# A change to a kernel

A Trainium2 kernel in raw Bass. Each change is traced through the code before it is run; then its result is given, and at the end why.

## The inputs

From the reference program:

~~~python
kernel_name = 'mk_macaron_d1_jaxref_r4_1d75a3'
_drawn_inputs = setup_inputs
def setup_inputs(seed: int=0):
    np.random.seed(seed)
    _w = jnp.asarray
    def _L0_attn_setup():
        import jax, jax.numpy as jnp
        import numpy as np
        EMB = 1024
        HEADS = 32
        SCALE = 4
        D = EMB // HEADS
        HKV = HEADS // SCALE
        B, S = (2, 512)
        key = jax.random.key(seed)
        ks = jax.random.split(key, 7)
        std = 0.02
        return {'x': jax.random.normal(ks[0], (B, S, EMB), jnp.float32), 'Wq': jax.random.normal(ks[1], (EMB, D, HEADS), jnp.float32) * std, 'bq': jnp.zeros((D, HEADS), jnp.float32), 'Wk': jax.random.normal(ks[2], (EMB, D, HKV), jnp.float32) * std, 'bk': jnp.zeros((D, HKV), jnp.float32), 'Wv': jax.random.normal(ks[3], (EMB, D, HKV), jnp.float32) * std, 'bv': jnp.zeros((D, HKV), jnp.float32)}
    _L0_attn_in = _L0_attn_setup()
    def _L0_ffn_setup():
        import jax, jax.numpy as jnp
        import numpy as np
        IN_F = 1024
        OUT_F = 1024
        N_CLUSTERS = 64
        THRESHOLD = 0.01
        TEMPERATURE = 0.1
        BATCH, SEQ = (4, 512)
        key = jax.random.key(seed)
        k1, k2, k3, k4, k5 = jax.random.split(key, 5)
        s = 1.0 / np.sqrt(IN_F)
        return {'input': jax.random.normal(k1, (BATCH, SEQ, IN_F), dtype=jnp.float32), 'weight': jax.random.normal(k2, (OUT_F, IN_F), dtype=jnp.float32) * s, 'bias': jax.random.uniform(k3, (OUT_F,), dtype=jnp.float32, minval=-s, maxval=s), 'centroids': jax.random.normal(k4, (N_CLUSTERS, IN_F), dtype=jnp.float32) * s, 'assignments': jax.random.randint(k5, (OUT_F,), 0, N_CLUSTERS, dtype=jnp.int32)}
    _L0_ffn_in = _L0_ffn_setup()
    _d = {'L0_attn_x': _L0_attn_in['x'], 'L0_attn_Wq': _L0_attn_in['Wq'], 'L0_attn_bq': _L0_attn_in['bq'], 'L0_attn_Wk': _L0_attn_in['Wk'], 'L0_attn_bk': _L0_attn_in['bk'], 'L0_attn_Wv': _L0_attn_in['Wv'], 'L0_attn_bv': _L0_attn_in['bv'], 'L0_ffn_weight': _L0_ffn_in['weight'], 'L0_ffn_bias': _L0_ffn_in['bias'], 'L0_ffn_centroids': _L0_ffn_in['centroids'], 'L0_ffn_assignments': _L0_ffn_in['assignments']}
    _x0 = _d['L0_attn_x']
    _d['L0_attn_x'] = jax.random.normal(jax.random.fold_in(jax.random.key(seed), 1), (4, 1024, 1024), dtype=_x0.dtype)
    del _x0
    return _d
def setup_inputs(seed=0):
    import zlib
    import numpy as np
    out = dict(_drawn_inputs(seed))
    spreads = {'L0_attn_bq': (0.0, 0.8), 'L0_attn_bk': (0.0, 0.8), 'L0_attn_bv': (0.0, 0.577)}
    factors = {'L0_ffn_bias': 4.42}
    for name, (base, spread) in spreads.items():
        noise = np.random.default_rng([zlib.crc32(name.encode()), seed]).standard_normal(out[name].shape)
        drawn = base * np.exp(spread * noise) if base else spread * noise
        out[name] = jnp.asarray(drawn.astype(out[name].dtype))
    for name, factor in factors.items():
        out[name] = (out[name] * factor).astype(out[name].dtype)
    return out
~~~

## The kernel

This version passes the check below. Parts that the changes do not touch are left out, as marked.

~~~python
import numpy as np
import concourse.bass as bass
from concourse import mybir
# ... lines 4 to 9 stand in the diff
AX = mybir.AxisListType
ds = bass.ds
P = 128
EMB = 1024
KB = EMB // P
HEADS = 32
SCALE = 4
D = EMB // HEADS
HKV = HEADS // SCALE
PROJ = 3 * HKV * D
NCL = 64
THRESHOLD = 0.01
INV_TEMPERATURE = 10.0
EPS = 1e-5
# ... lines 24 to 29 stand in the diff
    NT = x_d.shape[0]
    x2_d = nc.dram_tensor("x2_scratch", (NT, P, EMB), F32, kind="Internal").ap()
    qkv_d = nc.dram_tensor("qkv_scratch", (NT, 3 * HKV, P, D), F32, kind="Internal").ap()
    o_d = nc.dram_tensor("o_scratch", (NT, HKV, P, D), F32, kind="Internal").ap()
    ctx = ExitStack()
    with ctx:
        def sb(name, shape, dt=F32):
            return ctx.enter_context(nc.sbuf_tensor(name, shape, dt))
        def sem(name):
            return ctx.enter_context(nc.semaphore(name))
        w_hi, w_lo = sb("w_hi", [P, KB, EMB], F32R), sb("w_lo", [P, KB, EMB], F32R)
        proj_hi, proj_lo = sb("proj_hi", [P, KB, PROJ], F32R), sb("proj_lo", [P, KB, PROJ], F32R)
        cen = sb("cen", [P, KB, 2 * NCL], F32R)
        y_hi = [sb(f"y_hi{n}", [P, KB, P], F32R) for n in range(2)]
        y_lo = [sb(f"y_lo{n}", [P, KB, P], F32R) for n in range(2)]
        work = sb("work", [P, 15360])
        x_ring = work[:, 0:SLOTS * EMB].rearrange("p (s n) -> p s n", n=EMB)
        y_tok = [work[:, 5120:6144], work[:, 6144:7168]]
        probs = work[:, 7168:8192]
        probs_t = work[:, 8192:9216]
        v_diag = work[:, 9216:10240]
        q_diag = work[:, 10240:11264]
        qkv_tok = work[:, 11264:12032]
        k_diag = work[:, 12032:13056]
        v_head = work[:, 13056:13312]
        mask_half = work[:, 13312:14336]
        bias_half = work[:, 14336:15360]
        w_raw = probs
# ... lines 58 to 65 stand in the diff
        ffn_part = sb("ffn_part", [P, 2, HALF])
        o_head = sb("o_head", [P, HKV * D])
        o_tok = sb("o_tok", [P, HKV * D])
        ident = sb("ident", [P, P])
        ones = sb("ones", [P, P])
        minus_half = sb("minus_half", [P, 1])
# ... lines 72 to 79 stand in the diff
        var_eps = [sb(f"var_eps{n}", [P, 1]) for n in range(2)]
        minus_mean = [sb(f"minus_mean{n}", [P, 1]) for n in range(2)]
        norm = [sb(f"norm{n}", [P, 2]) for n in range(2)]
        norms = [sb(f"norms{n}", [P, NT, 2]) for n in range(2)]
        token_on = [sb(f"token_on{n}", [P, NT]) for n in range(2)]
# ... lines 85 to 92 stand in the diff
        row_max = sb("row_max", [P, HEADS])
        row_sum = sb("row_sum", [P, HEADS])
        row_inv = sb("row_inv", [P, HEADS])
        ps_t = ctx.enter_context(nc.psum_tensor("ps_t", [P, KB, P], F32))
# ... lines 97 to 102 stand in the diff
            if not isinstance(value, int) or value > 0:
                eng.wait_ge(semaphore, value)
        held = sem("held")
        def wait_alone(eng, semaphore, value):
            eng.wait_ge(semaphore, value)
            eng.sem_inc(held, 1)
        def product(pe, acc, hi, lo, w_h, w_l, cols):
            for k in range(KB):
                pe.matmul(acc, hi[:, k, :], w_h[:, k, cols], start=(k == 0), stop=False)
# ... lines 112 to 138 stand in the diff
            pool.wait_ge(step, t + 1)
# ... lines 140 to 146 stand in the diff
            return pair[:, 0:1], pair[:, 1:2]
        def normed(act, y, x, minus_mean_rstd, rstd):
            return act.activation(y, x, ACT.Identity, bias=minus_mean_rstd, scale=rstd)
        def cluster_max(dve, acc, step, t, acc_read, ready):
            dve.tensor_reduce(logit_c[:, :], acc.rearrange("p (s c) -> p c s", s=2), axis=AX.X,
                              op=ALU.add).then_inc(acc_read, 1)
            dve.wait_ge(acc_read, t + 1)
            dve.tensor_reduce(neg_max[:, :], logit_c[:, :], axis=AX.X, op=ALU.max, negate=True).then_inc(step, 1)
            dve.wait_ge(step, 4 * t + 1)
            dve.tensor_scalar_mul(exp_bias[:, :], neg_max[:, :], INV_TEMPERATURE).then_inc(ready, 1)
        def cluster_exp(act):
            return act.activation(exp_c[:, :], logit_c[:, :], ACT.Exp, bias=exp_bias[:, :],
                                  scale=INV_TEMPERATURE, accum_out=exp_sum[:, :])
        def cluster_probs(dve, n, step, t):
            dve.reciprocal(exp_inv[:, :], exp_sum[:, :]).then_inc(step, 1)
            dve.wait_ge(step, 4 * t + 2)
            dve.tensor_scalar(prob_c[:, :], exp_c[:, :], exp_inv[:, :], None, ALU.mult).then_inc(step, 1)
            dve.wait_ge(step, 4 * t + 3)
            dve.reduce_max(prob_max[:, :], prob_c[:, :], AX.X).then_inc(step, 1)
            dve.tensor_tensor(best[n][:, :], best[n][:, :], prob_c[:, :], ALU.max)
            dve.wait_ge(step, 4 * t + 4)
# ... lines 168 to 173 stand in the diff
        s_x_loaded = [sem(f"s_x_loaded{n}") for n in range(2)]
        s_step, s_var, s_power, s_norm = sem("s_step"), sem("s_var"), sem("s_power"), sem("s_norm")
        s_saved = sem("s_saved")
        s_y, s_t, s_hi, s_lo = sem("s_y"), sem("s_t"), sem("s_hi"), sem("s_lo")
# ... lines 178 to 201 stand in the diff
                            wait_alone(sp, s_x_loaded[n], (t - n) * 8)
                            sp.wait_ge(s_y, t - 3)
                        sp.dma_start(scan_slot(t), x_d[ds(t, 1)].rearrange("a p n -> (a p) n")
                                     ).then_inc(s_x_loaded[n], 16)
                def weights(k, srcs):
                    if not isinstance(k, int) or k > 0:
                        wait_alone(sp, q_summed, k)
                        wait_alone(sp, kv_moved, k)
# ... lines 210 to 216 stand in the diff
                    sp.dma_start(w_raw, W[ds(k * P, P), :]).then_inc(w_loaded, 16)
                    weights(k, [w[ds(k * P, P)].rearrange("p d h -> p (d h)") for w in (Wq, Wk, Wv)])
# ... lines 219 to 224 stand in the diff
                        sp.wait_ge(s_x_loaded[0], 16)
                sp.dma_start(w_raw, W[0:P, :]).then_inc(w_loaded, 16)
# ... lines 227 to 241 stand in the diff
                pool.memset(ones[:, :], 1.0)
                pool.memset(minus_half[:, :], -0.5)
                pool.memset(minus_one[:, :], -1.0)
                pool.iota(cluster_int[:, :], pattern=[[0, 1]], base=0, channel_multiplier=1).then_inc(const_set, 1)
                pool.wait_ge(ident_set, 1)
# ... lines 247 to 256 stand in the diff
                                       ALU.subtract).then_inc(proj_lo_set, 1)
                scan(pool, step, block)
            @block.scalar
# ... lines 260 to 293 stand in the diff
                dve.memset(best[0][:, :], 0.0)
                dve.memset(best[1][:, :], 0.0)
                dve.wait_ge(ident_set, 2)
# ... lines 297 to 332 stand in the diff
                pe.wait_ge(ident_set, 2)
                pe.wait_ge(cen_loaded, 16)
                for k in range(KB):
# ... lines 336 to 397 stand in the diff
        hi1, hi2, hi3 = sem("hi1"), sem("hi2"), sem("hi3")
# ... lines 399 to 405 stand in the diff
        q_loaded, k_loaded, v_loaded = sem("q_loaded"), sem("k_loaded"), sem("v_loaded")
        q_diag_ready, v_diag_ready = sem("q_diag_ready"), sem("v_diag_ready")
        scores_done, scores_read, exp_ready = sem("scores_done"), sem("scores_read"), sem("exp_ready")
        soft_step, probs_ready, heads_done = sem("soft_step"), sem("probs_ready"), sem("heads_done")
        o_ready, o_stored, o_loaded = sem("o_ready"), sem("o_stored"), sem("o_loaded")
        c_done, c_step, c_read, c_max, c_exp = sem("c_done"), sem("c_step"), sem("c_read"), sem("c_max"), sem("c_exp")
# ... lines 412 to 420 left out
        with nc.Block() as block:
            @block.sync
            def _(sp):
# ... lines 424 to 429 left out
                def step(i, ok):
# ... lines 431 to 454 left out
                    if ok(i - 2):
                        t = i - 2
                        sp.wait_ge(o_stored, 16 * t + 16)
                        wait(sp, x2_ready, t)
                        sp.dma_start(o_tok[:, :].rearrange("p (g d) -> p g d", g=HKV),
                                     o_d[ds(t, 1)].rearrange("a g k d -> (a k) g d")).then_inc(o_loaded, 16)
                    if ok(i - 1):
                        t = i - 1
                        sp.wait_ge(v_stored, 16 * t + 16)
                        v = qkv_d[ds(t, 1), 2 * HKV:3 * HKV]
# ... lines 465 to 479 stand in the diff
                def step(i, ok):
                    if ok(i + 1):
                        t = i + 1
                        act.wait_ge(x_loaded, 16 * t + 16)
                        wait(act, t2_done, i)
                        normed(act, y_tok[0], slot(t), *saved_norm(0, t)).then_inc(y1_ready, 1)
                    if ok(i - 2):
# ... lines 487 to 489 left out
                        for b in range(T4):
                            last = act.activation(q_diag.rearrange("p (j t d) -> p j t d", t=T4, d=D)[:, :, b, :],
                                                  q_head[:, :].rearrange("p (j d) -> p j d", d=D), ACT.Identity,
                                                  scale=own_t[:, b:b + 1])
# ... lines 494 to 514 left out
                    if ok(i - 2):
                        act.wait_ge(heads_done, i - 1)
                        wait(act, o_stored, 16 * (i - 2))
                        act.copy(o_head[:, :], ps_s[:, 0:HKV * D]).then_inc(o_ready, 1)
                        act.wait_ge(o_ready, i - 1)
                        act.dma_start(o_d[ds(i - 2, 1)].rearrange("a g (t r j) d -> r (a g t) (j d)", t=T4, r=R4),
                                      o_head[:, :]).then_inc(o_stored, 16)
# ... lines 522 to 527 stand in the diff
                def low_part(n, hi_sem, lo_sem, t):
                    dve.wait_ge(hi_sem, t + 1)
                    dve.tensor_tensor(y_lo[n][:, :, :], ps_t[:, :, :], y_hi[n][:, :, :].bitcast(F32),
                                      ALU.subtract).then_inc(lo_sem, 1)
# ... lines 532 to 545 left out
                def step(i, ok):
# ... lines 547 to 564 left out
                    if ok(i - 2):
# ... lines 566 to 568 left out
                        for b in range(T4):
                            last = dve.transpose(v_diag[32 * b:32 * b + 32, b:EMB:T4], v_head[32 * b:32 * b + 32, :])
# ... lines 571 to 575 left out
                    if ok(i - 2):
                        t = i - 2
                        groups = "p (c e) -> p c e"
                        wide = [P, HEADS, D]
# ... lines 580 to 607 left out
                    if ok(i - 1):
                        add_bias(i - 1, 1, slice(HALF, PROJ), v_stored)
                    if ok(i - 3):
                        dve.wait_ge(c_exp, i - 2)
# ... lines 612 to 617 stand in the diff
                def projection(t, cols):
                    pe.wait_ge(lo2, t + 1)
                    wait(pe, proj_read, 2 * t)
                    product(pe, ps_b[:, cols], y_hi[1], y_lo[1], proj_hi, proj_lo, cols).then_inc(proj_done, 1)
                def step(i, ok):
# ... lines 623 to 631 left out
                    if ok(i - 2):
# ... lines 633 to 637 left out
                        for j in range(J8):
                            last = pe.matmul(ps_s[:, j * P:(j + 1) * P], q_diag[:, j * P:(j + 1) * P],
# ... lines 640 to 660 left out
                    if ok(i - 2):
# ... lines 662 to 664 left out
                        for j in range(J8):
                            for r in range(R4):
                                c = prob_block(r, j)
                                last = pe.matmul(ps_s[32 * r:32 * r + 32, j * D:(j + 1) * D],
                                                 v_diag[:, (j * R4 + r) * 32:(j * R4 + r + 1) * 32],
                                                 probs_t[:, c:c + D], start=True, stop=True)
                        last.then_inc(heads_done, 1)
                    if ok(i):
                        pe.wait_ge(y2_ready, i + 1)
                        if ok(i + 1):
                            pe.wait_ge(lo1, i + 2)
# ... lines 676 to 683 stand in the diff
        def finish(eng, emit):
            for i in (-2, -1, 0, 1):
                emit(i, i % 2, lambda t: 0 <= t < NT)
            with eng.Fori(1, (NT - 2) // 2) as m:
# ... lines 688 to 691 left out
        with nc.Block() as block:
            @block.sync
            def _(sp):
                def load(t, n):
                    wait(sp, f_x_loaded[n], (t - n) * 8)
                    sp.dma_start(slot(t), x2_d[ds(t, 1)].rearrange("a p n -> (a p) n")).then_inc(f_x_loaded[n], 16)
                def step(i, par, ok):
                    if ok(i):
                        wait_alone(sp, f_step, 3 * i + 3)
                        wait(sp, f_out, 16 * i)
                        sp.dma_start(out_d[ds(i, 1)].rearrange("a p n -> (a p) n"), slot(i)).then_inc(f_out, 16)
                    if ok(i + 4):
                        if ok(i - 1):
                            sp.wait_ge(f_out, 16 * i)
                        load(i + 4, par)
                load(0, 0)
                load(1, 1)
                for i in (-2, -1):
                    step(i, i % 2, lambda t: 0 <= t < NT)
                step(0, 0, lambda t: 0 <= t < NT)
                step(1, 1, lambda t: 0 <= t < NT)
                with sp.Fori(1, (NT - 4) // 2) as m:
                    for u in range(2):
                        step(m * 2 + u, u, lambda t: True)
                for i in range(NT - 4, NT):
                    step(i, i % 2, lambda t: 0 <= t < NT)
                sp.wait_ge(f_out, 16 * NT)
            @block.vector
            def _(dve):
                def step(i, par, ok):
                    if ok(i + 1):
                        n = (par + 1) % 2
                        dve.wait_ge(f_hi, i + 2)
                        dve.tensor_tensor(y_lo[n][:, :, :], ps_t[:, :, :], y_hi[n][:, :, :].bitcast(F32),
                                          ALU.subtract).then_inc(f_lo, 1)
                    if ok(i):
                        dve.wait_ge(f_y, i + 1)
                        acc = (ps_a, ps_b)[par]
                        on = token_on[1][:, ds(i, 1)]
                        dve.scalar_tensor_tensor(slot(i), bias_half, on, slot(i), ALU.mult, ALU.add).then_inc(f_step, 1)
                        dve.wait_ge(f_step, 3 * i + 1)
                        for h in range(2):
                            cols = slice(h * HALF, (h + 1) * HALF)
                            dve.wait_ge(f_ffn, 2 * i + h + 1)
                            dve.scalar_tensor_tensor(ffn_part[:, h, :], acc[:, cols], on, mask_half[:, cols],
                                                     ALU.mult, ALU.mult).then_inc(f_read, 1)
# ... lines 738 to 743 stand in the diff
                def step(i, par, ok):
                    if ok(i + 1):
                        n = (par + 1) % 2
                        act.wait_ge(f_t, i + 2)
                        act.copy(y_hi[n][:, :, :], ps_t[:, :, :]).then_inc(f_hi, 1)
                    if ok(i + 2):
                        t = i + 2
# ... lines 751 to 756 stand in the diff
                def step(i, par, ok):
                    if ok(i + 1):
                        n = (par + 1) % 2
                        pe.wait_ge(f_y, i + 2)
                        wait(pe, f_lo, i + 1)
                        transposes(pe, y_tok[n]).then_inc(f_t, 1)
                    if ok(i):
                        pe.wait_ge(f_lo, i + 1)
                        wait(pe, f_read, 2 * (i - 1))
                        for h in range(2):
# ... lines 767 to 772 stand in the diff
def kernel(**inputs):
    import numpy as _np
# ... lines 775 to 788 left out
~~~

## The check

Each version is built for the chip and then run in the instruction-level simulator with its race detector on. The run must end, and the outputs must be finite and agree with the reference within bounds. A version can fail by a data race, a semaphore race, a deadlock, NaN or inf, wrong values, a read of memory that it has not written, or a refusal by the build. The simulator fills memory that was never written with NaN and refuses most reads of bytes that still belong to an earlier tile.

## Change 1, to the kernel above

~~~diff
--- before.py
+++ after.py
@@ -4,6 +4,7 @@
 from contextlib import ExitStack
 F32 = mybir.dt.float32
 F32R = mybir.dt.float32r
+BF16 = mybir.dt.bfloat16
 I32 = mybir.dt.int32
 ALU = mybir.AluOpType
 ACT = mybir.ActivationFunctionType
@@ -24,6 +25,7 @@
 T4, R4, J8 = 4, 4, 8
 SLOTS = 5
 HALF = 512
+GROUP = 4
 def macaron_kernel(nc, x_in, Wq, bq, Wk, bk, Wv, bv, W, ffn_bias, centroids, assignments, out):
     x_d = x_in.rearrange("b (n p) e -> (b n) p e", p=P)
     out_d = out.rearrange("b (n p) e -> (b n) p e", p=P)
@@ -58,8 +60,14 @@
         proj_raw = work[:, 8192:9728]
         proj_sum = qkv_tok
         cen_raw = work[0:NCL, 14336:15360]
-        assign_int = work[0:NCL, 7168:8192].bitcast(I32)
-        onehot = work[0:NCL, 8192:9216]
+        assign_int = work[0:NCL, 4096:5120].bitcast(I32)
+        assign = work[0:NCL, 13312:14336]
+        group_logit, group_exp = work[:, 12032:12288], work[:, 12288:12544]
+        group_best = work[:, 12544:12608]
+        group_max, group_sum, group_inv, group_top = (work[:, 12608 + GROUP * n:12608 + GROUP * (n + 1)]
+                                                      for n in range(4))
+        bias_raw = q_diag
+        cluster_on = mask_half[0:NCL, 0:P // 2].bitcast(BF16)
         proj_bias = sb("proj_bias", [P, PROJ])
         q_head = sb("q_head", [P, HKV * D])
         own_t = sb("own_t", [P, T4])
@@ -72,8 +80,7 @@
         minus_one = sb("minus_one", [P, 1])
         cluster_id = sb("cluster_id", [NCL, 1])
         cluster_int = sb("cluster_int", [NCL, 1], I32)
-        cluster_on = sb("cluster_on", [NCL, P])
-        hit = sb("hit", [P, NCL])
+        onehot = sb("onehot", [NCL, EMB], BF16)
         best = [sb(f"best{n}", [P, NCL]) for n in range(2)]
         bn = [sb(f"bn{n}", [P, 2, 6]) for n in range(2)]
         moments = [sb(f"moments{n}", [P, 2]) for n in range(2)]
@@ -85,8 +92,9 @@
         neg_max = sb("neg_max", [P, 1])
         exp_bias = sb("exp_bias", [P, 1])
         logit_c = sb("logit_c", [P, NCL])
+        hit = logit_c
         exp_c = sb("exp_c", [P, NCL])
-        prob_c = sb("prob_c", [P, NCL])
+        prob_c = exp_c
         exp_sum = sb("exp_sum", [P, 1])
         exp_inv = sb("exp_inv", [P, 1])
         prob_max = sb("prob_max", [P, 1])
@@ -97,6 +105,9 @@
         ps_a = ctx.enter_context(nc.psum_tensor("ps_a", [P, 2 * HALF], F32))
         ps_b = ctx.enter_context(nc.psum_tensor("ps_b", [P, 2 * HALF], F32))
         ps_s = ctx.enter_context(nc.psum_tensor("ps_s", [P, 2 * HALF], F32))
+        scan_ps = [ps_t[:, :, :], ps_s[:, :].rearrange("p (k n) -> p k n", n=P)]
+        weight_ps = ps_b[:, :].rearrange("p (k n) -> p k n", n=P)
+        group_ps = ps_a[:, 0:GROUP * 2 * NCL]
         def slot(t):
             return x_ring[:, ds(t % SLOTS, 1), :].rearrange("p a n -> p (a n)")
         def wait(eng, semaphore, value):
@@ -112,27 +123,28 @@
                 pe.matmul(acc, hi[:, k, :], w_l[:, k, cols], start=False, stop=False)
                 last = pe.matmul(acc, lo[:, k, :], w_h[:, k, cols], start=False, stop=(k == KB - 1))
             return last
-        def transposes(pe, src):
+        def transposes(pe, src, dst=None):
+            dst = ps_t if dst is None else dst
             for k in range(KB):
-                last = pe.transpose(ps_t[:, k, :], src[:, k * P:(k + 1) * P], ident[:, :])
+                last = pe.transpose(dst[:, k, :], src[:, k * P:(k + 1) * P], ident[:, :])
             return last
         def clusters(pe, acc, hi, lo):
             for k in range(KB):
                 pe.matmul(acc, hi[:, k, :], cen[:, k, :], start=(k == 0), stop=False)
                 last = pe.matmul(acc[:, 0:NCL], lo[:, k, :], cen[:, k, 0:NCL], start=False, stop=(k == KB - 1))
             return last
-        def layer_norm_stats(dve, x, n, step, t, var_ready, norm_ready):
+        def layer_norm_stats(dve, x, n, step, t, var_ready, norm_ready, sets=1):
             dve.bn_stats(bn[n][:, 0, :], x[:, 0:HALF])
             dve.bn_stats(bn[n][:, 1, :], x[:, HALF:EMB]).then_inc(step, 1)
-            wait(dve, norm_ready, t)
+            wait(dve, norm_ready, t + 1 - sets)
             wait_alone(dve, step, 2 * t + 1)
             dve.bn_aggr(moments[n][:, :], bn[n][:, :, :]).then_inc(step, 1)
             dve.wait_ge(step, 2 * t + 2)
             dve.tensor_scalar_add(var_eps[n][:, :], moments[n][:, 1:2], EPS).then_inc(var_ready, 1)
-        def layer_norm_factors(pool, n, t, var_ready, step, norm_ready, used, saved):
-            wait(pool, used, t)
+        def layer_norm_factors(pool, n, t, var_ready, step, norm_ready, used, saved, keep=None, sets=1):
+            wait(pool, used, t + 1 - sets)
             if saved is not None:
-                wait(pool, saved, t)
+                wait(pool, saved, t + 1 - sets)
             pool.wait_ge(var_ready, t + 1)
             pool.tensor_tensor(minus_mean[n][:, :], moments[n][:, 0:1], minus_one[:, :], ALU.mult)
             pool.tensor_tensor(norm[n][:, 1:2], var_eps[n][:, :], minus_half[:, :], ALU.pow).then_inc(step, 1)
@@ -140,7 +152,7 @@
             pool.tensor_tensor(norm[n][:, 0:1], minus_mean[n][:, :], norm[n][:, 1:2], ALU.mult).then_inc(norm_ready, 1)
             if saved is not None:
                 wait_alone(pool, norm_ready, t + 1)
-                pool.tensor_copy(norms[n][:, ds(t, 1), :].rearrange("p a b -> p (a b)"),
+                pool.tensor_copy(keep[:, ds(t, 1), :].rearrange("p a b -> p (a b)"),
                                  norm[n][:, :]).then_inc(saved, 1)
         def saved_norm(n, t):
             pair = norms[n][:, ds(t, 1), :].rearrange("p a b -> p (a b)")
@@ -168,6 +180,8 @@
             dve.tensor_scalar(token_on[n][:, ds(t, 1)], prob_max[:, :], THRESHOLD, None, ALU.is_gt)
         const_set, ident_set, cen_loaded = sem("const_set"), sem("ident_set"), sem("cen_loaded")
         cen_t, cen_hi, cen_lo = sem("cen_t"), sem("cen_hi"), sem("cen_lo")
+        assign_loaded, assign_set, onehot_set, bias_loaded = (sem("assign_loaded"), sem("assign_set"),
+                                                              sem("onehot_set"), sem("bias_loaded"))
         w_loaded, wt_done, wt_hi, wt_lo = sem("w_loaded"), sem("wt_done"), sem("wt_hi"), sem("wt_lo")
         raw_loaded, q_summed, kv_moved = sem("raw_loaded"), sem("q_summed"), sem("kv_moved")
         proj_hi_set, proj_lo_set = sem("proj_hi_set"), sem("proj_lo_set")
@@ -178,24 +192,29 @@
         s_c, s_cstep, s_cread, s_cmax, s_cexp = (sem("s_c"), sem("s_cstep"), sem("s_cread"), sem("s_cmax"),
                                                  sem("s_cexp"))
         HD = HKV * D
-        def scan(eng, step, block):
+        def scan(eng, step, block, group=None):
             def within(t):
                 return 0 <= t < NT
-            for i in (-1, 0, 1, 2):
-                step(i, i % 2, within, 0)
-            block(0, 2)
+            for i in (-2, -1, 0, 1):
+                step(i, i % 2, within, (i - 1) % GROUP, 0)
+            block(0)
             with eng.Fori(0, KB - 1) as m:
-                for u in range(4):
-                    step(m * 4 + (3 + u), (3 + u) % 2, lambda t: True, m + 1 if u == 0 else 0)
-                block(m + 1, m * 4 + 6)
-            for i in (NT - 1, NT):
-                step(i, i % 2, within, KB if i == NT - 1 else 0)
+                for u in range(GROUP):
+                    step(m * GROUP + (2 + u), u % 2, lambda t: True, (1 + u) % GROUP, m + (1 + u) // GROUP)
+                    if group is not None:
+                        group(m, u)
+                block(m + 1)
+            for i in (NT - 2, NT - 1, NT):
+                step(i, i % 2, within, (i - 1) % GROUP, NT // GROUP - 1)
+            if group is not None:
+                for u in (2, 3):
+                    group(NT // GROUP - 1, u)
         def scan_slot(t):
             return x_ring[:, ds(t % 4, 1), :].rearrange("p a n -> p (a n)")
         with nc.Block() as block:
             @block.sync
             def _(sp):
-                def step(i, par, ok, blocks=0):
+                def step(i, par, ok):
                     if ok(i + 4):
                         t, n = i + 4, par
                         if not isinstance(t, int) or t >= 4:
@@ -210,7 +229,7 @@
                     wait(sp, raw_loaded, 48 * k)
                     for src, a, b in zip(srcs, (0, EMB, EMB + HD), (EMB, EMB + HD, EMB + 2 * HD)):
                         sp.dma_start(proj_raw[:, a:b], src).then_inc(raw_loaded, 16)
-                def block(k, i):
+                def block(k):
                     k = k + 1
                     wait_alone(sp, wt_done, k)
                     wait(sp, w_loaded, 16 * k)
@@ -219,6 +238,7 @@
                 def within(t):
                     return 0 <= t < NT
                 sp.dma_start(cen_raw, centroids).then_inc(cen_loaded, 16)
+                sp.dma_start(assign_int, assignments.partition_broadcast(NCL)).then_inc(assign_loaded, 16)
                 for t in range(3):
                     sp.dma_start(scan_slot(t), x_d[t]).then_inc(s_x_loaded[t % 2], 16)
                     if t == 1:
@@ -227,15 +247,17 @@
                 weights(0, [w[0:P].rearrange("p d h -> p (d h)") for w in (Wq, Wk, Wv)])
                 sp.wait_ge(s_x_loaded[1], 16)
                 sp.dma_start(scan_slot(3), x_d[3]).then_inc(s_x_loaded[1], 16)
-                for i in (0, 1, 2):
+                for i in (0, 1):
                     step(i, i % 2, within)
-                block(0, 2)
+                block(0)
                 with sp.Fori(0, KB - 2) as m:
-                    for u in range(4):
-                        step(m * 4 + (3 + u), (3 + u) % 2, lambda t: True)
-                    block(m + 1, m * 4 + 6)
-                step(NT - 5, (NT - 5) % 2, within)
+                    for u in range(GROUP):
+                        step(m * GROUP + (2 + u), u % 2, lambda t: True)
+                    block(m + 1)
+                for i in (NT - 6, NT - 5):
+                    step(i, i % 2, within)
                 weights(KB, [b.rearrange("d h -> (d h)").partition_broadcast(P) for b in (bq, bk, bv)])
+                sp.dma_start(bias_raw, ffn_bias.partition_broadcast(P)).then_inc(bias_loaded, 16)
             @block.gpsimd
             def _(pool):
                 pool.memset(ident[:, :], 0.0).then_inc(ident_set, 1)
@@ -247,10 +269,10 @@
                 pool.affine_select(out=ident[:, :], in_=ident[:, :], compare_op=ALU.not_equal, fill=1.0, base=0,
                                    pattern=[[-1, P]], channel_multiplier=1).then_inc(ident_set, 1)
                 pool.wait_ge(const_set, 1)
-                def step(i, par, ok, blocks):
-                    if ok(i + 1):
-                        layer_norm_factors(pool, 0, i + 1, s_var, s_power, s_norm, s_y, s_saved)
-                def block(k, i):
+                def step(i, par, ok, q, g):
+                    if ok(i + 2):
+                        layer_norm_factors(pool, par, i + 2, s_var, s_power, s_norm, s_y, s_saved, norms[0], 2)
+                def block(k):
                     pool.wait_ge(proj_hi_set, k + 1)
                     pool.tensor_tensor(proj_lo[:, ds(k, 1), :].rearrange("p a n -> p (a n)"), proj_sum,
                                        proj_hi[:, ds(k, 1), :].rearrange("p a n -> p (a n)").bitcast(F32),
@@ -260,34 +282,35 @@
             def _(act):
                 act.wait_ge(cen_t, 1)
                 act.copy(cen[:, :, 0:NCL], ps_t[:, :, 0:NCL]).then_inc(cen_hi, 1)
-                def step(i, par, ok, blocks):
+                def step(i, par, ok, q, g):
                     if ok(i):
                         act.wait_ge(s_t, i + 1)
                         wait(act, s_c, i - 1)
-                        act.copy(y_hi[par][:, :, :], ps_t[:, :, :]).then_inc(s_hi, 1)
+                        act.copy(y_hi[par][:, :, :], scan_ps[par]).then_inc(s_hi, 1)
                     if ok(i + 1):
                         t, n = i + 1, (par + 1) % 2
                         act.wait_ge(s_norm, t + 1)
                         wait(act, s_t, t - 1)
-                        normed(act, y_tok[n], scan_slot(t), norm[0][:, 0:1], norm[0][:, 1:2]).then_inc(s_y, 1)
-                    if ok(i - 1):
-                        act.wait_ge(s_cmax, i)
-                        cluster_exp(act).then_inc(s_cexp, 1)
+                        normed(act, y_tok[n], scan_slot(t), norm[n][:, 0:1], norm[n][:, 1:2]).then_inc(s_y, 1)
+                def group(g, u):
+                    if u == 3:
+                        act.wait_ge(s_cmax, g + 1)
+                        act.activation(group_exp, group_logit, ACT.Exp, scale=INV_TEMPERATURE).then_inc(s_cexp, 1)
                 def move_kv(k, dst):
                     act.wait_ge(raw_loaded, 48 * k + 48)
                     for a, b in ((EMB, HD), (EMB + HD, 2 * HD)):
                         moved = act.copy(dst[:, b:b + HD].rearrange("p (g d) -> p d g", g=HKV),
                                          proj_raw[:, a:a + HD].rearrange("p (d g) -> p d g", g=HKV))
                     moved.then_inc(kv_moved, 1)
-                def block(k, i):
+                def block(k):
                     act.wait_ge(wt_done, k + 1)
-                    act.copy(w_hi[:, :, ds(k * P, P)], ps_t[:, :, :]).then_inc(wt_hi, 1)
+                    act.copy(w_hi[:, :, ds(k * P, P)], weight_ps).then_inc(wt_hi, 1)
                     wait(act, proj_lo_set, k)
                     move_kv(k, proj_sum)
                     act.wait_ge(q_summed, k + 1)
                     act.wait_ge(kv_moved, k + 1)
                     act.copy(proj_hi[:, ds(k, 1), :].rearrange("p a n -> p (a n)"), proj_sum).then_inc(proj_hi_set, 1)
-                scan(act, step, block)
+                scan(act, step, block, group)
                 move_kv(KB, proj_bias)
             @block.vector
             def _(dve):
@@ -297,36 +320,64 @@
                 dve.reduce_sum(own_t[:, :], ident[:, :].rearrange("p (c t) -> p t c", t=T4), AX.X)
                 dve.wait_ge(const_set, 1)
                 dve.tensor_copy(cluster_id[:, :], cluster_int[:, :])
+                dve.wait_ge(assign_loaded, 16)
+                dve.tensor_copy(assign, assign_int).then_inc(assign_set, 1)
+                dve.wait_ge(assign_set, 1)
+                dve.tensor_scalar(onehot[:, :], assign, cluster_id[:, :], None, ALU.is_equal).then_inc(onehot_set, 1)
                 dve.wait_ge(cen_hi, 1)
                 dve.tensor_tensor(cen[:, :, NCL:2 * NCL], ps_t[:, :, 0:NCL], cen[:, :, 0:NCL].bitcast(F32),
                                   ALU.subtract).then_inc(cen_lo, 1)
-                def step(i, par, ok, blocks):
-                    if ok(i + 1):
-                        t, n = i + 1, (par + 1) % 2
-                        dve.wait_ge(s_x_loaded[n], (t - n) * 8 + 16)
-                        layer_norm_stats(dve, scan_slot(t), 0, s_step, t, s_var, s_norm)
+                def step(i, par, ok, q, g):
+                    if ok(i + 2):
+                        t = i + 2
+                        dve.wait_ge(s_x_loaded[par], (t - par) * 8 + 16)
+                        layer_norm_stats(dve, scan_slot(t), par, s_step, t, s_var, s_norm, 2)
                     if ok(i):
                         dve.wait_ge(s_hi, i + 1)
-                        dve.tensor_tensor(y_lo[par][:, :, :], ps_t[:, :, :], y_hi[par][:, :, :].bitcast(F32),
+                        dve.tensor_tensor(y_lo[par][:, :, :], scan_ps[par], y_hi[par][:, :, :].bitcast(F32),
                                           ALU.subtract).then_inc(s_lo, 1)
-                    if ok(i - 1):
-                        t, n = i - 1, (par + 1) % 2
-                        dve.wait_ge(s_c, t + 1)
-                        cluster_max(dve, (ps_a, ps_b)[n][:, 0:2 * NCL], s_cstep, t, s_cread, s_cmax)
-                        dve.wait_ge(s_cexp, t + 1)
-                        cluster_probs(dve, 0, s_cstep, t)
+                def group(g, u):
+                    by_tile = "p (t c) -> p t c"
+                    wide = [P, GROUP, NCL]
+                    if u == 2:
+                        dve.wait_ge(s_c, g * GROUP + GROUP)
+                        dve.tensor_reduce(group_logit, group_ps.rearrange("p (t s c) -> p t c s", s=2, c=NCL),
+                                          axis=AX.X, op=ALU.add).then_inc(s_cread, 1)
+                        dve.wait_ge(s_cread, g + 1)
+                        dve.tensor_reduce(group_max, group_logit.rearrange(by_tile, c=NCL), axis=AX.X,
+                                          op=ALU.max).then_inc(s_cstep, 1)
+                        dve.wait_ge(s_cstep, g * 6 + 1)
+                        dve.tensor_tensor(group_logit.rearrange(by_tile, c=NCL),
+                                          group_logit.rearrange(by_tile, c=NCL),
+                                          group_max.unsqueeze(2).to_broadcast(wide), ALU.subtract).then_inc(s_cmax, 1)
+                    if u == 3:
+                        dve.wait_ge(s_cexp, g + 1)
+                        dve.reduce_sum(group_sum, group_exp.rearrange(by_tile, c=NCL), AX.X).then_inc(s_cstep, 1)
+                        dve.wait_ge(s_cstep, g * 6 + 2)
+                        dve.reciprocal(group_inv, group_sum).then_inc(s_cstep, 1)
+                        dve.wait_ge(s_cstep, g * 6 + 3)
+                        dve.tensor_tensor(group_exp.rearrange(by_tile, c=NCL), group_exp.rearrange(by_tile, c=NCL),
+                                          group_inv.unsqueeze(2).to_broadcast(wide), ALU.mult).then_inc(s_cstep, 1)
+                        dve.wait_ge(s_cstep, g * 6 + 4)
+                        dve.reduce_max(group_top, group_exp.rearrange(by_tile, c=NCL), AX.X).then_inc(s_cstep, 1)
+                        dve.reduce_max(group_best, group_exp.rearrange("p (t c) -> p c t", c=NCL),
+                                       AX.X).then_inc(s_cstep, 1)
+                        dve.wait_ge(s_cstep, g * 6 + 5)
+                        dve.tensor_scalar(token_on[0][:, ds(g * GROUP, GROUP)], group_top, THRESHOLD, None, ALU.is_gt)
+                        dve.wait_ge(s_cstep, g * 6 + 6)
+                        dve.tensor_tensor(best[0][:, :], best[0][:, :], group_best, ALU.max)
                 def sum_q(k, dst):
                     dve.wait_ge(raw_loaded, 48 * k + 48)
                     dve.tensor_reduce(dst[:, 0:HD].rearrange("p (g d) -> p g d", g=HKV),
                                       proj_raw[:, 0:EMB].rearrange("p (d g r) -> p g d r", g=HKV, r=SCALE),
                                       axis=AX.X, op=ALU.add).then_inc(q_summed, 1)
-                def block(k, i):
+                def block(k):
                     wait(dve, proj_lo_set, k)
                     sum_q(k, proj_sum)
                     dve.wait_ge(wt_hi, k + 1)
-                    dve.tensor_tensor(w_lo[:, :, ds(k * P, P)], ps_t[:, :, :], w_hi[:, :, ds(k * P, P)].bitcast(F32),
+                    dve.tensor_tensor(w_lo[:, :, ds(k * P, P)], weight_ps, w_hi[:, :, ds(k * P, P)].bitcast(F32),
                                       ALU.subtract).then_inc(wt_lo, 1)
-                scan(dve, step, block)
+                scan(dve, step, block, group)
                 sum_q(KB, proj_bias)
             @block.tensor
             def _(pe):
@@ -336,62 +387,43 @@
                     last = pe.transpose(ps_t[:, k, 0:NCL], cen_raw[:, k * P:(k + 1) * P], ident[0:NCL, 0:NCL])
                 last.then_inc(cen_t, 1)
                 pe.wait_ge(cen_lo, 1)
-                def step(i, par, ok, blocks):
+                def step(i, par, ok, q, g):
                     if ok(i):
                         pe.wait_ge(s_y, i + 1)
-                        wait(pe, s_lo, i)
-                        wait(pe, wt_lo, blocks)
-                        transposes(pe, y_tok[par]).then_inc(s_t, 1)
+                        wait(pe, s_lo, i - 1)
+                        transposes(pe, y_tok[par], scan_ps[par]).then_inc(s_t, 1)
                     if ok(i - 1):
                         t, n = i - 1, (par + 1) % 2
                         pe.wait_ge(s_lo, t + 1)
-                        wait(pe, s_cread, t - 1)
-                        clusters(pe, (ps_a, ps_b)[n][:, 0:2 * NCL], y_hi[n], y_lo[n]).then_inc(s_c, 1)
-                def block(k, i):
+                        if q == 0:
+                            wait(pe, s_cread, g)
+                        clusters(pe, group_ps[:, q * 2 * NCL:(q + 1) * 2 * NCL], y_hi[n], y_lo[n]).then_inc(s_c, 1)
+                def block(k):
                     pe.wait_ge(w_loaded, 16 * k + 16)
-                    pe.wait_ge(s_lo, i + 1)
-                    transposes(pe, w_raw).then_inc(wt_done, 1)
+                    wait(pe, wt_lo, k)
+                    transposes(pe, w_raw, weight_ps).then_inc(wt_done, 1)
                 scan(pe, step, block)
-        def select(n):
-            m_bias, m_assign = sem(f"m_bias{n}"), sem(f"m_assign{n}")
-            m_hit, m_count, m_on, m_step = (sem(f"m_hit{n}"), sem(f"m_count{n}"), sem(f"m_on{n}"),
-                                            sem(f"m_step{n}"))
-            m_rows, m_mask = sem(f"m_rows{n}"), sem(f"m_mask{n}")
-            with nc.Block() as block:
-                @block.sync
-                def _(sp):
-                    sp.dma_start(assign_int, assignments.partition_broadcast(NCL)).then_inc(m_assign, 16)
-                    sp.dma_start(bias_half, ffn_bias.partition_broadcast(P)).then_inc(m_bias, 16)
-                @block.gpsimd
-                def _(pool):
-                    if n == 0:
-                        pool.memset(v_diag, 0.0)
-                        pool.memset(k_diag, 0.0)
-                @block.vector
-                def _(dve):
-                    dve.tensor_scalar(hit[:, :], best[n][:, :], THRESHOLD, None, ALU.is_gt).then_inc(m_hit, 1)
-                    dve.wait_ge(m_assign, 16)
-                    dve.tensor_copy(onehot, assign_int).then_inc(m_step, 1)
-                    dve.wait_ge(m_step, 1)
-                    dve.tensor_scalar(onehot, onehot, cluster_id[:, :], None, ALU.is_equal).then_inc(m_step, 1)
-                    dve.wait_ge(m_count, 1)
-                    dve.tensor_scalar(cluster_on[:, :], ps_b[0:NCL, 0:P], 1.0, 0.5, ALU.min, ALU.mult).then_inc(m_on, 1)
-                    dve.wait_ge(m_rows, 1)
-                    dve.tensor_copy(mask_half, ps_a[:, :]).then_inc(m_mask, 1)
-                    dve.wait_ge(m_mask, 1)
-                    dve.wait_ge(m_bias, 16)
-                    dve.tensor_tensor(bias_half, bias_half, mask_half, ALU.mult)
-                @block.tensor
-                def _(pe):
-                    pe.wait_ge(m_hit, 1)
-                    pe.matmul(ps_b[0:NCL, 0:P], hit[:, :], ones[:, :], start=True, stop=True).then_inc(m_count, 1)
-                    pe.wait_ge(m_on, 1)
-                    pe.wait_ge(m_step, 2)
-                    for h in range(2):
-                        last = pe.matmul(ps_a[:, h * HALF:(h + 1) * HALF], cluster_on[:, :],
-                                         onehot[:, h * HALF:(h + 1) * HALF], start=True, stop=True)
-                    last.then_inc(m_rows, 1)
-        select(0)
+        m_hit, m_count, m_on = sem("m_hit"), sem("m_count"), sem("m_on")
+        m_rows, m_mask, m_bias = sem("m_rows"), sem("m_mask"), sem("m_bias")
+        def select_vector(dve, n):
+            dve.tensor_scalar(hit[:, :], best[n][:, :], THRESHOLD, None, ALU.is_gt).then_inc(m_hit, 1)
+            dve.wait_ge(m_count, n + 1)
+            dve.tensor_scalar(cluster_on, ps_s[0:NCL, 0:P], 1.0, 0.5, ALU.min, ALU.mult).then_inc(m_on, 1)
+            dve.wait_ge(bias_loaded, 16 * n + 16)
+            dve.wait_ge(m_mask, n + 1)
+            dve.tensor_tensor(bias_half, bias_raw, mask_half, ALU.mult).then_inc(m_bias, 1)
+            dve.wait_ge(m_bias, n + 1)
+        def select_tensor(pe, n):
+            pe.wait_ge(m_hit, n + 1)
+            pe.matmul(ps_s[0:NCL, 0:P], hit[:, :], ones[:, :], start=True, stop=True).then_inc(m_count, 1)
+            pe.wait_ge(m_on, n + 1)
+            for h in range(2):
+                last = pe.matmul(ps_s[:, h * HALF:(h + 1) * HALF], cluster_on,
+                                 onehot[:, h * HALF:(h + 1) * HALF], start=True, stop=True)
+            last.then_inc(m_rows, 1)
+        def select_scalar(act, n):
+            act.wait_ge(m_rows, n + 1)
+            act.copy(mask_half, ps_s[:, :]).then_inc(m_mask, 1)
         x_loaded, x2_ready, x2_stored = sem("x_loaded"), sem("x2_ready"), sem("x2_stored")
         y1_ready, y2_ready, y3_ready = sem("y1_ready"), sem("y2_ready"), sem("y3_ready")
         t1_done, t2_done, t3_done = sem("t1_done"), sem("t2_done"), sem("t3_done")
@@ -399,7 +431,7 @@
         lo1, lo2, lo3 = sem("lo1"), sem("lo2"), sem("lo3")
         ffn_done, ffn_read, x1_step = sem("ffn_done"), sem("ffn_read"), sem("x1_step")
         ln2_step, var2, power2, norm2 = sem("ln2_step"), sem("var2"), sem("power2"), sem("norm2")
-        saved3 = sem("saved3")
+        saved3, zeroed = sem("saved3"), sem("zeroed")
         ln3_step, var3, power3, norm3 = sem("ln3_step"), sem("var3"), sem("power3"), sem("norm3")
         proj_done, proj_read, qk_stored, v_stored = (sem("proj_done"), sem("proj_read"), sem("qk_stored"),
                                                      sem("v_stored"))
@@ -465,15 +497,21 @@
                         wait(sp, v_diag_ready, t)
                         sp.dma_start(v_head, v.rearrange("a g (n j) e -> (a n) g (j e)", j=J8)).then_inc(v_loaded, 16)
                 load(0)
+                sp.wait_ge(zeroed, 1)
                 main(sp, step)
+                sp.wait_ge(scores_done, NT)
+                sp.dma_start(bias_raw, ffn_bias.partition_broadcast(P)).then_inc(bias_loaded, 16)
                 sp.wait_ge(x2_stored, 16 * NT)
             @block.gpsimd
             def _(pool):
                 def step(i, ok):
                     if ok(i - 3):
-                        layer_norm_factors(pool, 1, i - 3, var3, power3, norm3, y3_ready, saved3)
+                        layer_norm_factors(pool, 1, i - 3, var3, power3, norm3, y3_ready, saved3,
+                                           norms[1])
                     if ok(i):
                         layer_norm_factors(pool, 0, i, var2, power2, norm2, y2_ready, None)
+                pool.memset(v_diag, 0.0)
+                pool.memset(k_diag, 0.0).then_inc(zeroed, 1)
                 main(pool, step)
             @block.scalar
             def _(act):
@@ -522,6 +560,7 @@
                     if ok(i):
                         act.wait_ge(t2_done, i + 1)
                         act.copy(y_hi[1][:, :, :], ps_t[:, :, :]).then_inc(hi2, 1)
+                select_scalar(act, 0)
                 main(act, step)
             @block.vector
             def _(dve):
@@ -612,6 +651,8 @@
                         cluster_probs(dve, 1, c_step, i - 3)
                     if ok(i):
                         low_part(1, hi2, lo2, i)
+                select_vector(dve, 0)
+                dve.wait_ge(zeroed, 1)
                 main(dve, step)
             @block.tensor
             def _(pe):
@@ -676,8 +717,8 @@
                         else:
                             pe.wait_ge(lo3, i - 2)
                         transposes(pe, y_tok[0]).then_inc(t2_done, 1)
+                select_tensor(pe, 0)
                 main(pe, step)
-        select(1)
         f_x_loaded = [sem(f"f_x_loaded{n}") for n in range(2)]
         f_y, f_t, f_hi, f_lo = sem("f_y"), sem("f_t"), sem("f_hi"), sem("f_lo")
         f_ffn, f_read, f_step, f_out = sem("f_ffn"), sem("f_read"), sem("f_step"), sem("f_out")
@@ -738,6 +779,7 @@
                             dve.wait_ge(f_read, 2 * i + h + 1)
                             dve.tensor_tensor(slot(i)[:, cols], slot(i)[:, cols], ffn_part[:, h, :],
                                               ALU.add).then_inc(f_step, 1)
+                select_vector(dve, 1)
                 finish(dve, step)
             @block.scalar
             def _(act):
@@ -751,6 +793,7 @@
                         act.wait_ge(f_x_loaded[par], (t - par) * 8 + 16)
                         wait(act, f_t, i + 1)
                         normed(act, y_tok[par], slot(t), *saved_norm(1, t)).then_inc(f_y, 1)
+                select_scalar(act, 1)
                 finish(act, step)
             @block.tensor
             def _(pe):
@@ -767,6 +810,7 @@
                             cols = slice(h * HALF, (h + 1) * HALF)
                             product(pe, (ps_a, ps_b)[par][:, cols], y_hi[par], y_lo[par], w_hi, w_lo,
                                     cols).then_inc(f_ffn, 1)
+                select_tensor(pe, 1)
                 finish(pe, step)
 _INS = ["L0_attn_x", "L0_attn_Wq", "L0_attn_bq", "L0_attn_Wk", "L0_attn_bk", "L0_attn_Wv", "L0_attn_bv",
         "L0_ffn_weight", "L0_ffn_bias", "L0_ffn_centroids", "L0_ffn_assignments"]
~~~

### Trace

1. Diff in order.
- `BF16` and `GROUP = 4` are added.
- `assign_int` moves to work 4096:5120, `assign` to 13312:14336. The `group_*` views lie in 12032:12624, `bias_raw` is `q_diag` (10240:11264), and `cluster_on` is a bf16 view of `mask_half`.
- `onehot` becomes its own bf16 tensor; `hit` aliases `logit_c`, `prob_c` aliases `exp_c`.
- PSUM: `scan_ps` = `ps_t`/`ps_s`, `weight_ps` = `ps_b`, `group_ps` = first bank of `ps_a`.
- `transposes` gains `dst`; the norm helpers gain `sets` and `keep`.
- New semaphores: `assign_*`, `onehot_set`, `bias_loaded`, shared `m_*`, `zeroed`.
- `scan`, the sync loads and all five engines' scan steps are re-indexed; softmax is done per four tiles.
- `select` splits into per-engine functions run at the head of the main and final blocks.

2. Scan indices. NT=32. Prologue steps are -2..1. `Fori(0, 7)` gives i = 4m+2+u, so 2..29; the tail is 30, 31, 32. The parity of i is u%2. Cluster tile i-1 = 4m+1+u gives q=(1+u)%4 and g=m+(1+u)//4, as written. Tail tiles 29, 30, 31 give q=1, 2, 3 and g=7. Group (m,2) follows step 4m+4, whose cluster tile is 4m+3, so `s_c` reaches 4m+4, the awaited value. The last `group(7, 2)` awaits 32 after step 32. Counts agree.

3. Sync loads. Tiles 0..3 come first; steps 0 and 1 load 4 and 5; `Fori(0, 6)` covers i=2..25, loading 6..29; steps 26 and 27 load 30 and 31. `block(0)`..`block(6)` load W rows 1..7. A load into slot t%4 awaits `s_y` t-3, meaning tile t-4 was normalised. At m=2, step 13 loads tile 17 and needs tile 13 normalised, which Scalar does in step 12. `block(3)` then needs `wt_done` 4, which Tensor posts after its step 13. No cycle here.

4. Can two norm sets overrun? Statistics of t await `s_norm` t-1, so tile t-2's factors have finished with `moments[n]` and `var_eps[n]`. Pool awaits `s_y` t-1 before rewriting `norm[n]`, and `s_saved` t-1 before that too. `wait` skips the negative constant at t=0. Argument positions match both new signatures, and `keep` is given wherever `saved` is.

5. Transposes and y buffers. Tensor awaits `s_lo` i-1, so tile i-2 has left `scan_ps[par]`. Scalar awaits `s_c` i-1 before rewriting `y_hi[par]`; Vector's `y_lo[par]` follows `s_hi`, which is later still. `y_tok[n]` awaits `s_t` t-1. The use of `ps_t` by the centroids is closed by `pe.wait_ge(cen_lo, 1)`.

6. Does the shared bank of `group_ps` lose sums? Four ranges of 128 fp32 columns fill 2 KiB exactly. Each `start` clears written bits over the whole bank (the Trainium skill's PSUM page), but clears no data, and Tensor finishes range q before opening q+1. Completed sums remain. The next group's q=0 overwrites after `wait(pe, s_cread, g)`: at m=0, u=3, g=1, and Vector posts `s_cread` 1 in `group(0, 2)`. Vector reads only after all four ranges, so the bank is not shared in time.

7. Weight blocks. Tensor's `block(k)` awaits `w_loaded` 16k+16 and `wt_lo` k, then fills `ps_b`. Scalar copies on `wt_done`, Vector subtracts on `wt_hi`. The dropped `blocks` wait belonged to the sharing of `ps_t`, which is gone.

8. Group softmax. `s_cstep` increments: max 1, sum 2, reciprocal 3, multiply 4, top 5, best 6; six per group, matching `g * 6`. Scalar awaits `s_cmax` g+1 and posts `s_cexp`; Vector's `group(g,3)` comes after a step whose `s_hi` Scalar posts before its own group work, so no deadlock. Rewriting `group_logit` in g+1 follows the `s_cexp` wait of g. Scalar's next `group_exp` write follows `s_cmax`, posted by a Vector instruction behind the last readers. Exp of 10*(logit-max) equals the former formula.

9. Is `tensor_reduce(group_logit, ...)` legal? Output is `[P, 256]`, input reduces to `[P, 4, 64]`; element count and order agree. Whether the builder compares ranks is not printed, and the Trainium skill does not say. A residual risk.

10. One-hot. `assign_loaded` 16, cast to `assign`, `assign_set`, compare. `cluster_id` is written earlier on Vector and is covered by the `assign_set` wait. Slot 4 of the ring is unused by the scan, which takes t%4. `mask_half` has no other scan user.

11. Select 0. Vector writes `hit`; Tensor counts into `ps_s` after `m_hit`; Vector reads after `m_count` and writes `cluster_on`; Tensor multiplies after `m_on`, both operands bf16, 64 partitions; Scalar overwrites `mask_half` after `m_rows`, so `cluster_on` has been consumed. Vector awaits `m_mask` and `bias_loaded`, then `m_bias` before main. Values 0, 0.5, 1 are exact in bf16. Could main's scores hit `ps_s` before Scalar's copy ends? They consume `q_diag`, written by Scalar behind that copy.

12. `bias_raw`. The first load writes 10240:11264 while `proj_raw` ends at 9728. Vector's read precedes its projection stores, from which `q_head` and then `q_diag` follow. The reload stands behind `sp.wait_ge(scores_done, NT)`; the increment line of `scores_done` is left out, one per tile by its name. Select 1 awaits 32.

13. Zeroing. `k_diag` and `v_diag` are cleared at main's head; sync awaits `zeroed` before `main`, Vector before its transposes. The `group_*` bytes under `k_diag` are dead by then. Pool waits on nothing there; earlier users lie in the previous block.

14. Aliases. `prob_c` in `exp_c`: the multiply is elementwise in place; the next Scalar exp awaits `c_max`, posted behind Vector's `best` update. `hit` in `logit_c`: Vector passes `m_count` before any later write.

15. Space, bytes per partition. w 65536, proj 49152, cen 4096, y 16384, work 61440: 196608. `proj_bias` 3072, `q_head` 1024, `own_t` 16, `ffn_part` 4096, `o_head`/`o_tok` 2048, `ident`/`ones` 1024: 207888. Scalars and ids 16, `onehot` 2048, `best` 512, `bn` 96, `moments` 16, small sets 32, `norms` 512, `token_on` 256, logits 512, five scalars 20, rows 384: 212292. The limit is about 208 KiB. Padding each small tensor to 32 bytes adds about 508, giving 212800, which still fits. Coarser padding would not; the allocator's rule is not printed.

16. Select 1 runs after main. `best[1]` is complete, `ps_s` is idle in the final block, and `mask_half`/`bias_half` are rewritten before Vector's first final step. The bf16 `bitcast` of an fp32 slice gives `[64, 128]`, the shape the matmul takes.

17. Weighing. No ordering or count fails. Residual doubts are builder matters: tight space, reduce rank, size-changing bitcast. The riskiest new access is the packed `group_ps` bank, closed by `wait(pe, s_cread, g)` with `dve.wait_ge(s_c, g * GROUP + GROUP)`. Forecast: the version passes.

Verdict before the run: it passes the check (chance of passing: 84 in 100).

### Result

The version passed the check.

## Why change 1 passed

A near version failed with a data race:

~~~text
PsumBankConflict: PSUM bank conflict (core 0): Activation READ(ps_s) and the earlier DVE READ(ps_s) both use PSUM bank 6, partitions 0-31, and nothing orders them: the earlier instruction is DVE instruction #267 and engine Activation is only synchronized with DVE instructions through #266.
Prior Instruction I-1632 : DVE TensorTensor wait:S[m_rows]>=1 out=[dt.float32@work_set+14336:[[15360, 128], [1, 1024]]] in=[dt.float32@work_set+10240:[[15360, 128], [1, 1024]], dt.float32@ps_s_set:[[1024, 128], [1, 1024]]] op=AluOpType.mult  update:S[m_bias]++1
[cut]
~~~

From that version to this one:

~~~diff
--- before.py
+++ after.py
@@ -411,8 +411,7 @@
             dve.tensor_scalar(cluster_on, ps_s[0:NCL, 0:P], 1.0, 0.5, ALU.min, ALU.mult).then_inc(m_on, 1)
             dve.wait_ge(bias_loaded, 16 * n + 16)
-            dve.wait_ge(m_rows, n + 1)
-            dve.tensor_tensor(bias_half, bias_raw, ps_s[:, :], ALU.mult).then_inc(m_bias, 1)
+            dve.wait_ge(m_mask, n + 1)
+            dve.tensor_tensor(bias_half, bias_raw, mask_half, ALU.mult).then_inc(m_bias, 1)
             dve.wait_ge(m_bias, n + 1)
-            dve.wait_ge(m_mask, n + 1)
         def select_tensor(pe, n):
             pe.wait_ge(m_hit, n + 1)
~~~

The easiest break was the end of `select_vector`. `last.then_inc(m_rows, 1)` releases Scalar, whose `act.copy(mask_half, ps_s[:, :])` reads both banks of `ps_s`.

In this version Vector does not read `ps_s` at that point. It waits for `dve.wait_ge(m_mask, n + 1)` and multiplies `bias_raw` by `mask_half` in SBUF. The increment of `m_mask` sits on the copy, so it fires when the copy completes. The only read of `ps_s` in `select_vector`, the clamp into `cluster_on`, precedes Scalar's copy through `m_on`, the matmuls and `m_rows`.

The near version let Vector wait on `m_rows` too and use `ps_s[:, :]` as an input. Its message names that pair: the DVE TensorTensor with `wait:S[m_rows]>=1`, #267, and the Activation read, both on bank 6, with Activation synchronised only through #266. Its later `dve.wait_ge(m_mask, n + 1)` came after the multiply, so it ordered nothing between the two reads.

The deciding rule is stated by the Trainium skill's PSUM page and enforced by the message: two engines may not access one bank and quadrant at once, two reads included. The page reports wrong data for such readers on trn2. The near version on a chip: not run.

The trace in hindsight. The forecast was right. Step 11 decided it by following `m_rows` to Scalar's copy and `m_mask` to Vector. It treated `m_mask` as protection of data only, and never asked whether Vector and Scalar could read the same `ps_s` bank together, which is the risk the near run shows.



Step 12 took the increment of `scores_done` from its name, and its claim about the projection stores rests on left-out lines. The pass settles, for this build and simulator, the doubts of steps 9, 15 and 17: the reduce ranks, the space with unprinted padding, and the bf16 `bitcast`.

To carry over. When a result in PSUM gets a second consumer on another engine, check that the two reads are ordered, since one producer semaphore that releases both lets them meet in a bank. Here the second engine waits for the first engine's copy and reads that copy from SBUF.
